# A change to a kernel

A Trainium2 kernel in Tile for eight cores. Each change is traced through the code before it is run; then its result is given, and at the end why.

## The inputs

From the reference program:

~~~python
kernel_name = 'mk_conv_attn_hybrid_d2_conv_nchw256_7828d5'
~~~

The reference program's inputs, by name, type and shape, before any split over the cores:

~~~text
x: bfloat16 [8, 256, 32, 32]
L0_conv_w_qkv: bfloat16 [256, 1536]
L0_conv_b_qkv: bfloat16 [1536]
L0_conv_w_out: bfloat16 [512, 256]
L0_conv_b_out: bfloat16 [256]
L1_attn_W: bfloat16 [256, 256]
L1_ffn_router_w: bfloat16 [8, 256]
L1_ffn_w1: bfloat16 [8, 256, 256]
L1_ffn_b1: bfloat16 [8, 256]
L1_ffn_w2: bfloat16 [8, 256, 256]
L1_ffn_b2: bfloat16 [8, 256]
~~~

## The kernel

This version passes the check below. Parts that the changes do not touch are left out, as marked.

~~~python
import concourse.bass as bass
import concourse.tile as tile
from concourse import mybir
from concourse.libnrt import PhysicalAddress, get_dma_mask_from_physical, logical_to_physical_core_id
F32 = mybir.dt.float32
BF16 = mybir.dt.bfloat16
ACTF = mybir.ActivationFunctionType
ALU = mybir.AluOpType
AX = mybir.AxisListType
GROUPS = [list(range(8))]
def input_shard_spec():
    return {"x": (("core_a", "core_b", "hbm"), None, None, None)}
def make_ident(nc, t):
    nc.gpsimd.memset(t, 0.0)
    nc.gpsimd.affine_select(
        out=t, in_=t, compare_op=ALU.not_equal, fill=1.0, base=0,
        pattern=[[-1, 128]], channel_multiplier=1,
    )
def kernel(tc, ins, outs):
# ... lines 20 to 28 left out
    with tc.tile_pool(name="const", bufs=1) as cp, \
         tc.tile_pool(name="ps", bufs=1, space=bass.MemoryType.PSUM) as pp:
        def big(n, dt=F32):
            return pp.tile([128, 4096 // (4 if dt == F32 else 2)], dt, name=n, tag="big", bufs=3)
        def mm(n, dt=F32):
            return pp.tile([128, 2048 // (4 if dt == F32 else 2)], dt, name=n, tag="mm", bufs=2)
        xT = cp.tile([128, 2, 1024], BF16, name="xT")
        wq = cp.tile([128, 2, 1536], BF16, name="wq")
        bq_st = cp.tile([128, 2, 64], BF16, name="bq_st")
        wz = cp.tile([128, 512], BF16, name="wz")
# ... lines 39 to 50 left out
        ident = cp.tile([128, 128], BF16, name="ident")
        make_ident(nc, ident[:])
        bv = cp.tile([128, 8, 64], BF16, name="bv")
        nc.gpsimd.dma_start(out=bv[:], in_=b_qkv.rearrange("(h t d) -> h t d", h=8, t=3)[:, 2, :].partition_broadcast(128))
        bo = cp.tile([128, 256], BF16, name="bo")
        nc.gpsimd.dma_start(out=bo[:], in_=b_out[:].partition_broadcast(128))
        wo = cp.tile([128, 8, 256], BF16, name="wo")
# ... lines 58 to 60 left out
        Wt = cp.tile([128, 2, 256], BF16, name="Wt")
        nc.sync.dma_start(out=Wt[:], in_=W.rearrange("(k p) d -> p k d", p=128))
        rb_st = cp.tile([128, 2, 256], BF16, name="rb_st")
# ... lines 64 to 66 left out
        b2t = cp.tile([128, 256], BF16, name="b2t")
        nc.gpsimd.memset(b2t[:], 0.0)
        nc.sync.dma_start(out=b2t[0:8, :], in_=b2[:])
        w1t = cp.tile([128, 8, 2, 256], BF16, name="w1t")
        w2t = cp.tile([128, 8, 2, 256], BF16, name="w2t")
        for e0 in range(0, 8, 2):
            nc.sync.dma_start(out=w1t[:, e0:e0 + 2], in_=w1[e0:e0 + 2].rearrange("e (k p) f -> p e k f", p=128))
            nc.sync.dma_start(out=w2t[:, e0:e0 + 2], in_=w2[e0:e0 + 2].rearrange("e (k p) f -> p e k f", p=128))
        neghalf = cp.tile([128, 8], F32, name="neghalf")
        nc.gpsimd.memset(neghalf[:], -0.5)
        rev = cp.tile([128, 4, 8], F32, name="rev")
        for e in range(8):
            nc.gpsimd.memset(rev[:, :, e:e + 1], float(8 - e))
        bqT = cp.tile([128, 24], F32, name="bqT")
        bq8 = cp.tile([128, 1], F32, name="bq8")
        rbT = cp.tile([128, 2, 2, 8], BF16, name="rbT")
        b1T = cp.tile([128, 2, 8], F32, name="b1T")
        ones = cp.tile([128, 128], F32, name="ones")
        nc.gpsimd.memset(ones[:], 1.0)
        half = cp.tile([128, 1], F32, name="half")
        nc.gpsimd.memset(half[:], 0.5)
        ibo = cp.tile([128, 128], BF16, name="ibo")
        nc.gpsimd.memset(ibo[:], 1.0 / 128)
# ... lines 90 to 100 stand in the diff
        k_sb = cp.tile([128, 8, 1024], BF16, name="k_sb")
        v_sb = cp.tile([128, 8, 512], BF16, name="v_sb")
        resT = cp.tile([128, 8, 512], BF16, name="resT")
        Z = cp.tile([128, 9, 8], F32, name="Z")
        shift = cp.tile([128, 1], F32, name="shift")
        sched = tc.manual_schedule(engines={PE, ACT, DVE, POOL})
        sched.__enter__()
        def proj_q(h, on_act=False):
            ps = mm("psq")
            for kc in range(2):
                for hf in range(2):
                    nc.tensor.matmul(ps[hf * 64:hf * 64 + 64, :], lhsT=wq5[:, kc, h, 0, :],
                                     rhs=xT[:, kc, hf * 512:hf * 512 + 512], start=kc == 0, stop=kc == 1)
            if on_act:
                nc.scalar.activation(out=q_sb[:, h, :], in_=ps[:], func=ACTF.Identity, bias=bq8[:], scale=0.125)
            else:
                nc.vector.tensor_scalar(out=q_sb[:, h, :], in0=ps[:], scalar1=bqT[:, 3 * h:3 * h + 1], scalar2=0.125, op0=ALU.add, op1=ALU.mult)
        def proj_k(h, hf):
            ps = mm("psk")
            for kc in range(2):
                for dup in range(2):
                    nc.tensor.matmul(ps[dup * 64:dup * 64 + 64, :], lhsT=wq5[:, kc, h, 1, :],
                                     rhs=xT[:, kc, hf * 512:hf * 512 + 512], start=kc == 0, stop=kc == 1)
            nc.vector.tensor_scalar(out=k_sb[:, h, hf * 512:hf * 512 + 512], in0=ps[:], scalar1=bqT[:, 3 * h + 1:3 * h + 2], scalar2=None, op0=ALU.add)
        def proj_v(jt):
            ps = mm("psv")
            for kc in range(2):
                nc.tensor.matmul(ps[:], lhsT=xT[:, kc, jt * 128:jt * 128 + 128], rhs=wq5[:, kc, :, 2, :], start=kc == 0, stop=kc == 1)
            nc.vector.tensor_tensor(out=v_sb[:, jt, :], in0=ps[:], in1=bv[:].rearrange("p h d -> p (h d)"), op=ALU.add)
        osum = {}
        def obank(c):
            t = osum[c // 2]
            o = (c % 2) * 256
            return (t[:, o:o + 256], t[:, 512 + o:512 + o + 256])
        def opre_a(p):
            t = osum[p] = big("osum")
            for hf in range(2):
                nc.tensor.matmul(t[:, hf * 512:hf * 512 + 512], lhsT=ibo[:], rhs=bo[:].unsqueeze(1).to_broadcast([128, 2, 256]), start=True, stop=False, skip_group_check=True)
        def opre_b(p):
            for c in (2 * p, 2 * p + 1):
                for hf in range(2):
                    nt = hf * 4 + c
                    for kc in range(2):
                        nc.tensor.matmul(obank(c)[hf][:, kc * 128:kc * 128 + 128], lhsT=xT[:, kc, nt * 128:nt * 128 + 128], rhs=ident[:], start=False, stop=False, skip_group_check=True)
        def oheads(p, hs):
            for c in (2 * p, 2 * p + 1):
                for h in hs:
                    for hf in range(2):
                        nc.tensor.matmul(obank(c)[hf], lhsT=resT[hf * 64:hf * 64 + 64, h, c * 128:c * 128 + 128], rhs=wo[hf * 64:hf * 64 + 64, h, :],
                                         start=False, stop=h == H - 1, skip_group_check=True)
        with tc.tile_pool(name="P", bufs=2) as Pp, tc.tile_pool(name="sm", bufs=2) as sp:
            wps = mm("warm")
            for i in range(10):
                nc.tensor.matmul(wps[:], lhsT=wz[:, 0:128], rhs=wz[:], start=True, stop=True)
            tp = mm("tp", BF16)
            nc.tensor.transpose(tp[:, 0:128], bq_st[:].rearrange("p a d -> p (a d)"), ident[:])
            nc.vector.tensor_copy(bqT[:], tp[:, 0:24])
            nc.vector.tensor_scalar(out=bq8[:], in0=bqT[:, 0:1], scalar1=0.125, scalar2=None, op0=ALU.mult)
            Ps, pvs, sct = {}, {}, {}
            zjunk = sp.tile([128, 512], BF16, name="zjunk", bufs=1)
            by_dve = lambda h, jt: 1 <= h <= 6 and jt in (1, 2, 3, 4)
            def qk(s):
# ... lines 163 to 165 left out
                ps = sct[s] = big("pss")
                for hf in range(2):
                    nc.tensor.matmul(ps[:, hf * 512:hf * 512 + 512], lhsT=k_sb[hf * 64:hf * 64 + 64, h, jt * 128:jt * 128 + 128],
                                     rhs=q_sb[hf * 64:hf * 64 + 64, h, :], start=True, stop=True)
# ... lines 170 to 173 left out
            def zsum(s):
                h, jt = divmod(s, 8)
                if by_dve(h, jt):
                    nc.vector.tensor_tensor_reduce(out=zjunk[:], in0=Ps[h][:, jt, 0:512], in1=Ps[h][:, jt, 512:1024], scale=1.0, scalar=0.0,
                                                   op0=ALU.add, op1=ALU.add, accum_out=Z[:, h, jt:jt + 1])
            def pv_scale(h):
                rz = sp.tile([128, 8], F32, name="rz")
                nc.vector.reciprocal(rz[:], Z[:, h, :])
                vs = sp.tile([128, 8, 64], BF16, name="vs")
                nc.vector.tensor_tensor(out=vs[:], in0=v_sb[:, :, h * 64:h * 64 + 64], in1=rz[:].unsqueeze(2).to_broadcast([128, 8, 64]), op=ALU.mult)
                pvs[h] = [vs, None]
            def pv_mm(h, jt, src=None):
                vs = pvs[h][0]
                if jt == 0:
                    pvs[h][1] = mm("pspv")
                acc = pvs[h][1]
                P = src if src is not None else Ps[h]
                for hf in range(2):
                    nc.tensor.matmul(acc[hf * 64:hf * 64 + 64, :], lhsT=vs[:, jt, :], rhs=P[:, jt, hf * 512:hf * 512 + 512],
# ... lines 193 to 197 left out
            def pv_few(h, j0, j1):
                if j0 == 0:
                    pvs[h] = [sp.tile([128, 8, 64], BF16, name="vs"), None]
                vs, n = pvs[h][0], j1 - j0
                rz = sp.tile([128, 8], F32, name="rz")
                nc.vector.reciprocal(rz[:, 0:n], Z[:, h, j0:j1])
                nc.vector.tensor_tensor(out=vs[:, j0:j1], in0=v_sb[:, j0:j1, h * 64:h * 64 + 64], in1=rz[:, 0:n].unsqueeze(2).to_broadcast([128, n, 64]), op=ALU.mult)
# ... lines 205 to 207 left out
            def l1_shift(step):
                if step == 0:
                    sq = sp.tile([128, 512], F32, name="sq", bufs=1)
# ... lines 211 to 213 left out
                if step == 1:
                    ssq = shf["ssq"] = sp.tile([128, 1], F32, name="ssq")
                    nc.vector.tensor_reduce(out=ssq[:], in_=shf["sq"][:], axis=AX.X, op=ALU.add)
                if step == 2:
                    ps = mm("pssq")
                    nc.tensor.matmul(ps[:, 0:1], lhsT=ones[:], rhs=shf["ssq"][:], start=True, stop=True)
                    tot = sp.tile([128, 1], F32, name="tot")
                    nc.vector.tensor_copy(tot[:], ps[:, 0:1])
                    root = sp.tile([128, 1], F32, name="root")
                    nc.gpsimd.tensor_tensor(out=root[:], in0=tot[:], in1=half[:], op=ALU.pow)
                    nc.gpsimd.tensor_scalar(out=shift[:], in0=root[:], scalar1=-3.2, scalar2=0.0, op0=ALU.mult, op1=ALU.add)
            def stage_small():
                tp = mm("tps", BF16)
                for i in range(2):
                    for k in range(2):
                        j = i * 2 + k
                        nc.tensor.transpose(tp[:, j * 128:j * 128 + 128], rb_st[:, i, k * 128:k * 128 + 128], ident[:])
                tpv = tp[:, 0:512].rearrange("p (i k e) -> p i k e", i=2, k=2)
# ... lines 232 to 299 left out
                        pv_few(7, 6, 7)
                        pv_few(7, 7, 8)
                        pv_out(7, parts=2)
                        opre_a(1)
                        oheads(0, [7])
                        opre_b(1)
                        oheads(1, range(8))
        lp = tc.alloc_tile_pool(name="late", bufs=1, reuse_waits="tile")
        t1 = lp.tile([128, 8, 256], F32, name="t1")
        t2 = t1
        xn = lp.tile([128, 8, 258], BF16, name="xn")
# ... lines 311 to 317 stand in the diff
        rs1 = lp.tile([128, 8], F32, name="rs1")
        nm1 = lp.tile([128, 8], F32, name="nm1")
        st2 = lp.tile([128, 8, 2], F32, name="st2")
        rs2 = lp.tile([128, 8], F32, name="rs2")
        nm2 = lp.tile([128, 8], F32, name="nm2")
        RZ = lp.tile([128, 8], F32, name="RZ")
# ... lines 324 to 332 stand in the diff
                ve = sp.tile([128, 2], F32, name="ve")
                nc.vector.tensor_scalar(out=ve[:], in0=st[:, sl, 1], scalar1=eps, scalar2=None, op0=ALU.add)
                nc.gpsimd.tensor_tensor(out=rs[:, sl], in0=ve[:], in1=neghalf[:, 0:2], op=ALU.pow)
            def negmean(st, rs, nm, sl):
                nc.vector.scalar_tensor_tensor(out=nm[:, sl], in0=st[:, sl, 0], scalar=-1.0, in1=rs[:, sl], op0=ALU.mult, op1=ALU.mult)
            def norm_a(dst, src, nm, rs, nt):
                nc.scalar.activation(out=dst, in_=src, func=ACTF.Identity, bias=nm[:, nt:nt + 1], scale=rs[:, nt:nt + 1])
            def norm_v(dst, src, st, rs, nt):
                nc.vector.tensor_scalar(out=dst, in0=src, scalar1=st[:, nt, 0:1], scalar2=rs[:, nt:nt + 1], op0=ALU.subtract, op1=ALU.mult)
            def pos(nt):
                return (nt % 4) * 2 + nt // 4
            def nat(j):
                return (j % 2) * 4 + j // 2
            def stats2(srcs, st, nts):
                b6 = [sp.tile([128, 6], F32, name="b6") for _ in srcs]
                for t, src in zip(b6, srcs):
                    nc.vector.bn_stats(t[:], src)
                for t, nt in zip(b6, nts):
                    nc.vector.bn_aggr(st[:, nt, :], t[:])
            def mid(fast):
                cs = lambda c: slice(c, 8, 4)
                tps, zps = {}, {}
                zps[0] = big("zpa")
                def warm(t, n):
# ... lines 357 to 367 stand in the diff
                    for hf in range(2):
                        for k in range(2):
                            nc.tensor.transpose(tps[c][:, (k * 2 + hf) * 128:(k * 2 + hf) * 128 + 128], xn[:, hf * 4 + c, k * 128:k * 128 + 128], ident[:])
                def xevac(c):
                    nc.vector.tensor_copy(xnT[:, :, c * 256:c * 256 + 256], tps[c][:, 0:512].rearrange("p (k n) -> p k n", k=2))
                def zproj(c):
                    zp = zps[c // 2][:, (c % 2) * 512:(c % 2) * 512 + 512]
                    for d in range(2):
                        for k in range(2):
                            nc.tensor.matmul(zp[:, d * 256:d * 256 + 256], lhsT=Wt[:, k, d * 128:d * 128 + 128], rhs=xnT[:, k, c * 256:c * 256 + 256], start=k == 0 and d == 0, stop=k == 1 and d == 1, skip_group_check=True)
                def zevac(c, act):
                    zp = zps[c // 2][:, (c % 2) * 512:(c % 2) * 512 + 512]
                    o, i = zT[:, :, c * 256:c * 256 + 256], zp.rearrange("p (d n) -> p d n", d=2)
                    if act:
# ... lines 382 to 427 stand in the diff
                for i in range(2):
                    j = 2 * mp + i
                    for k in range(2):
                        nc.tensor.matmul(S[:, i * 512:i * 512 + 512], lhsT=zT[:, k, j * 128:j * 128 + 128], rhs=xnT[:, k, h * 512:h * 512 + 512], start=k == 0, stop=k == 1)
            def s_exp(mp, h):
                nc.scalar.activation(out=PT[:, 2 * mp:2 * mp + 2, h * 512:h * 512 + 512], in_=ss[mp, h][:].rearrange("p (i n) -> p i n", i=2), func=ACTF.Exp, bias=shift[:])
# ... lines 434 to 458 stand in the diff
                if fast:
                    s_all(1, 1)
                y_mm(0, [3])
                if fast:
                    s_all(2, 1)
                    s_all(3, 1)
            def y_out(n0):
                for nt in (n0, n0 + 1):
                    nc.vector.reciprocal(RZ[:, nt:nt + 1], ys[nt][:, 256:257])
                    nc.vector.scalar_tensor_tensor(out=t2[:, nt, :], in0=ys[nt][:, 0:256], scalar=RZ[:, nt:nt + 1], in1=t1[:, nt, :], op0=ALU.mult, op1=ALU.add)
            def y_stats(n0):
                nts = (n0, n0 + 1)
# ... lines 471 to 484 stand in the diff
                        nc.tensor.transpose(tp[:, (k * 2 + i) * 128:(k * 2 + i) * 128 + 128], xbs[GT[g][i0 + i]][:, k * 128:k * 128 + 128], ident[:])
                o, s = xn2T[g][:, :, i0 * 128:i0 * 128 + 256], tp[:, 0:512].rearrange("p (k n) -> p k n", k=2)
                if act:
                    nc.scalar.copy(out=o, in_=s)
                else:
                    nc.vector.tensor_copy(o, s)
            B3 = [128, 4, 8]
            def bc(t):
                return t.unsqueeze(2).to_broadcast(B3)
            rt = {}
            def router_a(g):
                ps = big("psl")
                for i in range(4):
                    for k in range(2):
                        nc.tensor.matmul(ps[:, i * 8:i * 8 + 8], lhsT=xn2T[g][:, k, i * 128:i * 128 + 128], rhs=rbT[:, 0, k, :], start=(i == 0 and k == 0), stop=(i == 3 and k == 1), skip_group_check=True)
                psv = ps[:, 0:32].rearrange("p (t e) -> p t e", t=4)
                m4 = sp.tile([128, 4], F32, name="m4")
                d = sp.tile(B3, F32, name="d")
                nc.vector.tensor_reduce(out=m4[:], in_=psv, axis=AX.X, op=ALU.max)
                nc.vector.tensor_tensor(out=d[:], in0=psv, in1=bc(m4[:]), op=ALU.subtract)
                rt[g] = d
            def router_b(g):
                d = rt[g]
                th = sp.tile(B3, F32, name="th")
                nc.scalar.activation(out=th[:], in_=d[:], func=ACTF.Tanh, scale=0.5)
                key = sp.tile(B3, F32, name="key")
                nc.vector.scalar_tensor_tensor(out=key[:], in0=rev[:], scalar=2e-6, in1=d[:], op0=ALU.mult, op1=ALU.add)
                v8 = sp.tile(B3, F32, name="v8")
                for i in range(4):
                    nc.vector.max(out=v8[:, i, :], in_=key[:, i, :])
                den = sp.tile(B3, F32, name="den")
                nc.vector.tensor_scalar(out=den[:], in0=th[:], scalar1=-1.0, scalar2=1.0, op0=ALU.mult, op1=ALU.add)
                sel = sp.tile(B3, F32, name="sel")
                nc.vector.tensor_tensor(out=sel[:], in0=key[:], in1=v8[:, :, 1:2].to_broadcast(B3), op=ALU.is_ge)
                nc.vector.reciprocal(den[:], den[:])
                E = sp.tile(B3, F32, name="E")
                nc.vector.scalar_tensor_tensor(out=E[:], in0=th[:], scalar=1.0, in1=den[:], op0=ALU.add, op1=ALU.mult)
                s4 = sp.tile([128, 4], F32, name="s4")
                nc.vector.tensor_tensor(out=sel[:], in0=sel[:], in1=E[:], op=ALU.mult)
                nc.vector.tensor_reduce(out=s4[:], in_=E[:], axis=AX.X, op=ALU.add)
                dn = sp.tile([128, 4], F32, name="dn")
                nc.vector.tensor_reduce(out=dn[:], in_=sel[:], axis=AX.X, op=ALU.add)
                nc.vector.scalar_tensor_tensor(out=dn[:], in0=s4[:], scalar=1e-12, in1=dn[:], op0=ALU.mult, op1=ALU.max)
# ... lines 528 to 534 stand in the diff
            def router_d(g):
# ... lines 536 to 544 stand in the diff
                    for k in range(2):
                        nc.tensor.matmul(hp[:, f * 512:f * 512 + 512], lhsT=w1t[:, e, k, f * 128:f * 128 + 128], rhs=xn2T[g][:, k, :], start=k == 0, stop=k == 1)
                for f in range(2):
                    nc.scalar.activation(out=gelu_t(g, e)[:, f, :], in_=hp[:, f * 512:f * 512 + 512], func=ACTF.Gelu, bias=b1T[:, f, e:e + 1])
# ... lines 549 to 565 stand in the diff
                    y_stats(n0)
                for n0 in (0, 4):
# ... lines 568 to 595 stand in the diff
                nc.vector.tensor_reduce(out=f4[:, 1:2], in_=zf, axis=AX.X, op=ALU.min)
                nc.vector.tensor_scalar(out=f4[:, 4:5], in0=f4[:, 0:1], scalar1=1e33, scalar2=None, op0=ALU.is_gt)
                nc.vector.scalar_tensor_tensor(out=f4[:, 5:6], in0=f4[:, 1:2], scalar=1e-26, in1=f4[:, 4:5], op0=ALU.is_lt, op1=ALU.max)
            def check_b():
                nc.vector.tensor_reduce(out=f4[:, 2:3], in_=RZ[:], axis=AX.X, op=ALU.max)
                nc.vector.tensor_reduce(out=f4[:, 3:4], in_=RZ[:], axis=AX.X, op=ALU.min)
                nc.vector.scalar_tensor_tensor(out=f4[:, 6:7], in0=f4[:, 2:3], scalar=1e26, in1=f4[:, 5:6], op0=ALU.is_gt, op1=ALU.max)
                nc.vector.scalar_tensor_tensor(out=f4[:, 7:8], in0=f4[:, 3:4], scalar=1e-33, in1=f4[:, 6:7], op0=ALU.is_lt, op1=ALU.max)
            def check_c():
                ps = mm("psf")
                nc.tensor.matmul(ps[0:1, 0:1], lhsT=f4[:, 7:8], rhs=ones[:, 0:1], start=True, stop=True)
                nc.vector.tensor_copy(flag[:], ps[0:1, 0:1])
            def l0_safe():
                for h in range(H):
                    nmx = sp.tile([128, 8], F32, name="nmx")
                    for jt in range(8):
                        S = big("S0")
                        for hf in range(2):
                            nc.tensor.matmul(S[:, hf * 512:hf * 512 + 512], lhsT=k_sb[hf * 64:hf * 64 + 64, h, jt * 128:jt * 128 + 128],
                                             rhs=q_sb[hf * 64:hf * 64 + 64, h, :], start=True, stop=True)
                        nc.vector.tensor_reduce(out=nmx[:, jt:jt + 1], in_=S[:], axis=AX.X, op=ALU.max, negate=True)
# ... lines 617 to 623 stand in the diff
                        pv_mm(h, jt, PT)
                    pv_out(h)
            def l1_safe():
                for j in range(8):
                    S = big("S1")
                    for hf in range(2):
                        for k in range(2):
# ... lines 631 to 649 stand in the diff
                    opre_b(p)
                    oheads(p, range(8))
                mid(False)
# ... lines 653 to 683 stand in the diff
                        me = arm.pa.phys
                        if rank == 0:
                            total = 0
                            for r in range(1, 8):
                                src = logical_to_physical_core_id(base + r, arm.node_id_4, trn_type="TRN2")
                                total += bin(get_dma_mask_from_physical(src, me)).count("1")
                            tcc.wait_entry_barrier(synchronizes=[every[i][:]])
                            tcc.wait_inc(tcc.sems[i], total, acquire=[every[i][:]])
                        else:
                            dst = logical_to_physical_core_id(base, arm.node_id_4, trn_type="TRN2")
                            pa = PhysicalAddress.from_phys(dst, node_id=arm.node_id_4)
                            tcc.remote_dma(
                                every[i][:, rank - 1], ob[i][:],
# ... lines 697 to 735 stand in the diff
~~~

## The check

Each version is built for the chip and then run in the instruction-level simulator with its race detector on. The run must end, and the outputs must be finite and agree with the reference within bounds. A version can fail by a data race, a semaphore race, a deadlock, NaN or inf, wrong values, a read of memory that it has not written, or a refusal by the build. The simulator fills memory that was never written with NaN and refuses most reads of bytes that still belong to an earlier tile. Tile gives a tile its slot at its first write; tiles of one tag take their slots in the order in which the code first writes them, while other ready work may be reordered; a deadlock over slots is found when the kernel is built.

## Change 1, to the kernel above

~~~diff
--- before.py
+++ after.py
@@ -90,11 +90,11 @@
         cw = [cp.tile([128, 4, 128], BF16, name=f"cw{g}") for g in range(2)]
         for g in range(2):
             nc.gpsimd.memset(cw[g][:], 0.0)
-        PIECES = [(0, 256, (0, 1)), (512, 256, (0, 1)), (256, 256, (0, 1)), (768, 256, (0,)), (768, 256, (1,))]
+        PIECES = [(0, (0, 1), 0), (0, (0, 1), 1), (1, (0, 1), 0), (1, (0,), 1), (1, (1,), 1)]
         GT = [(0, 1, 4, 5), (2, 3, 6, 7)]
         every = []
-        for i, (_, ln, ds) in enumerate(PIECES):
-            ev = cp.tile([128, 7, len(ds), ln], BF16, name=f"every{i}")
+        for i, (_, qs, _) in enumerate(PIECES):
+            ev = cp.tile([128, 7, len(qs), 256], BF16, name=f"every{i}")
             nc.gpsimd.memset(ev[:], 0.0)
             every.append(ev)
         q_sb = cp.tile([128, 8, 512], BF16, name="q_sb")
@@ -311,7 +311,7 @@
         nc.gpsimd.memset(xn[:, :, 256:258], 1.0)
         xnT = lp.tile([128, 2, 1024], BF16, name="xnT")
         zT = lp.tile([128, 2, 1024], BF16, name="zT")
-        PT = lp.tile([128, 8, 1024], BF16, name="PT", tag="PT")
+        PT = lp.tile([128, 8, 1024], BF16, name="PT")
         xn2T = [lp.tile([128, 2, 512], BF16, name=f"xn2T{g}") for g in range(2)]
         u = lp.tile([128, 8, 256], BF16, name="u")
         st1 = lp.tile([128, 8, 2], F32, name="st1")
@@ -324,9 +324,10 @@
         ge = [lp.tile([128, 2, 512], BF16, name=f"ge{e}") for e in range(8)]
         cbc = [lp.tile([128, 8, 512], BF16, name=f"cbc{g}") for g in range(2)]
         cT = [lp.tile([128, 512], BF16, name=f"cT{g}") for g in range(2)]
-        ob = [lp.tile([128, len(ds), ln], BF16, name=f"ob{i}") for i, (_, ln, ds) in enumerate(PIECES)]
+        ob = [lp.tile([128, len(qs), 256], BF16, name=f"ob{i}") for i, (_, qs, _) in enumerate(PIECES)]
+        ge1 = lp.tile([128, 8, 2, 512], BF16, name="geB")
         flag = lp.tile([1, 1], mybir.dt.int32, name="flag")
-        with tc.tile_pool(name="wk", bufs=2) as wp, tc.tile_pool(name="sm1", bufs=4) as sp, \
+        with tc.tile_pool(name="sm1", bufs=2) as sp, \
              tc.tile_pool(name="dr", bufs=1, space=bass.MemoryType.DRAM) as dp:
             cd = [dp.tile([8, 512], BF16, name=f"cd{g}") for g in range(2)]
             def rstd(st, rs, sl, eps):
@@ -357,11 +358,14 @@
                     for i in range(n):
                         nc.tensor.matmul(t[:, 0:512], lhsT=wz[:, 0:128], rhs=wz[:], start=True, stop=True)
                 def st(c):
-                    stats2(obank(c), st1, (c, c + 4))
+                    stats2([t1[:, c, :], t1[:, c + 4, :]], st1, (c, c + 4))
                     rstd(st1, rs1, cs(c), 1e-5)
                 def xnorm(c):
-                    negmean(st1, rs1, nm1, cs(c))
-                    norm_a(xn[:, c, 0:256], t1[:, c, :], nm1, rs1, c)
+                    if c < 2:
+                        negmean(st1, rs1, nm1, cs(c))
+                        norm_a(xn[:, c, 0:256], t1[:, c, :], nm1, rs1, c)
+                    else:
+                        norm_v(xn[:, c, 0:256], t1[:, c, :], st1, rs1, c)
                     norm_v(xn[:, c + 4, 0:256], t1[:, c + 4, :], st1, rs1, c + 4)
                 def xtrans(c):
                     tps[c] = mm("tpa", BF16)
@@ -382,46 +386,47 @@
                         nc.scalar.copy(out=o, in_=i)
                     else:
                         nc.vector.tensor_copy(o, i)
-                def t1copy(p):
-                    for hf in range(2):
-                        n0 = hf * 4 + 2 * p
-                        nc.scalar.copy(out=t1[:, n0:n0 + 2, :], in_=osum[p][:, hf * 512:hf * 512 + 512].rearrange("p (a n) -> p a n", a=2))
-                warm(zps[0], 2)
+                def t1copy(c):
+                    nc.scalar.copy(out=t1[:, c:c + 5:4, :], in_=osum[c // 2][:].rearrange("p (h n) -> p h n", h=2)[:, :, (c % 2) * 256:(c % 2) * 256 + 256])
+                t1copy(0)
+                t1copy(1)
                 st(0)
                 st(1)
-                t1copy(0)
+                warm(zps[0], 2)
                 xnorm(0)
                 xtrans(0)
                 warm(zps[0], 1)
                 xnorm(1)
                 xevac(0)
                 xtrans(1)
+                t1copy(2)
                 st(2)
                 xevac(1)
                 zproj(0)
                 zevac(0, True)
                 zproj(1)
                 zevac(1, True)
+                t1copy(3)
                 st(3)
                 if fast:
-                    s_mm(0, 0)
-                    s_mm(1, 0)
-                t1copy(1)
-                if fast:
-                    s_exp(0, 0)
+                    s_all(0, 0)
+                    s_all(1, 0)
+                y_alloc_b(0)
                 xnorm(2)
                 xtrans(2)
+                if fast:
+                    y_mm(0, [0], (2, 4))
                 xevac(2)
-                if fast:
-                    s_exp(1, 0)
                 xnorm(3)
                 xtrans(3)
-                xevac(3)
                 zps[1] = big("zpb")
                 zproj(2)
                 zevac(2, False)
+                if fast:
+                    y_mm(0, [1], (2, 4))
+                xevac(3)
                 zproj(3)
-                zevac(3, True)
+                zevac(3, False)
             ys, ss = {}, {}
             def s_mm(mp, h):
                 S = ss[mp, h] = big("S")
@@ -434,25 +439,29 @@
             def s_all(mp, h):
                 s_mm(mp, h)
                 s_exp(mp, h)
-            def y_mm(h, mps):
+            def y_mm(h, mps, r=(0, 4)):
                 for mp in mps:
-                    for nt in GT[h]:
+                    for nt in GT[h][r[0]:r[1]]:
                         for j in (2 * mp, 2 * mp + 1):
                             nc.tensor.matmul(ys[nt], lhsT=PT[:, j, pos(nt) * 128:pos(nt) * 128 + 128], rhs=xn[:, nat(j), 0:257], start=j == 0, stop=j == 7)
-            def y_alloc(h):
-                for nt in GT[h][:2]:
-                    ys[nt] = mm("psy")[:, 0:257]
+            def y_alloc_a(h, fast=True):
+                if fast:
+                    for nt in GT[h][:2]:
+                        ys[nt] = mm("psy")[:, 0:257]
+                else:
+                    t = big("psyc")
+                    for i, nt in enumerate(GT[h][:2]):
+                        ys[nt] = t[:, i * 512:i * 512 + 257]
+            def y_alloc_b(h):
                 t = big("psyb")
                 for i, nt in enumerate(GT[h][2:]):
                     ys[nt] = t[:, i * 512:i * 512 + 257]
             def l1_a(fast):
                 if fast:
                     s_all(2, 0)
-                y_alloc(0)
-                y_mm(0, [0])
-                if fast:
                     s_all(3, 0)
-                y_mm(0, [1])
+                y_alloc_a(0, fast)
+                y_mm(0, [0, 1], (0, 2) if fast else (0, 4))
                 if fast:
                     s_all(0, 1)
                 y_mm(0, [2])
@@ -471,14 +480,14 @@
                 stats2([t2[:, nt, :] for nt in nts], st2, nts)
                 rstd(st2, rs2, slice(n0, n0 + 2), 1e-5)
             def resid(nt):
-                nc.gpsimd.tensor_tensor(out=u[:, nt, :], in0=t2[:, nt, :], in1=xbs[nt][:], op=ALU.add)
-            xbs = [lp.tile([128, 256], BF16, name=f"xb{nt}") for nt in range(8)]
+                nc.gpsimd.tensor_tensor(out=u[:, nt, :], in0=t2[:, nt, :], in1=xbs[nt], op=ALU.add)
+            xbs = [zT[:, nt // 4, (nt % 4) * 256:(nt % 4) * 256 + 256] for nt in range(8)]
             def norm2(nt, act):
                 xb = xbs[nt]
                 if act:
-                    norm_a(xb[:], t2[:, nt, :], nm2, rs2, nt)
+                    norm_a(xb, t2[:, nt, :], nm2, rs2, nt)
                 else:
-                    norm_v(xb[:], t2[:, nt, :], st2, rs2, nt)
+                    norm_v(xb, t2[:, nt, :], st2, rs2, nt)
             def trans2(g, i0, tp, act):
                 for i in range(2):
                     for k in range(2):
@@ -528,7 +537,7 @@
                 nc.vector.reciprocal(dn[:], dn[:])
                 nc.vector.tensor_tensor(out=cw[g][:, :, 0:8], in0=sel[:], in1=bc(dn[:]), op=ALU.mult)
             def router_c(g):
-                tp = mm("tpc", BF16)
+                tp = big("tpc", BF16)
                 for i in range(4):
                     nc.tensor.transpose(tp[:, i * 128:i * 128 + 128], cw[g][:, i, :], ident[:])
                 nc.vector.tensor_copy(cT[g][:], tp[:, 0:512])
@@ -536,9 +545,9 @@
                 nc.sync.dma_start(out=cd[g][:], in_=cT[g][0:8, :])
                 for e in range(0, 8, 2):
                     nc.sync.dma_start(out=cbc[g][:, e:e + 2], in_=cd[g][e:e + 2, :].partition_broadcast(128))
-            ge1 = []
+            ya = {}
             def gelu_t(g, e):
-                return ge[e][:] if g == 0 else ge1[0][:, e]
+                return ge[e][:] if g == 0 else ge1[:, e]
             def up(g, e):
                 hp = big("hp")
                 for f in range(2):
@@ -549,17 +558,52 @@
             def scale(g, e):
                 t = gelu_t(g, e)
                 nc.vector.tensor_tensor(out=t, in0=t, in1=cbc[g][:, e, :].unsqueeze(1).to_broadcast([128, 2, 512]), op=ALU.mult)
-            def down(g, q, e, dst, first):
-                for d, ps in dst:
-                    for f in range(2):
-                        nc.tensor.matmul(ps, lhsT=w2t[:, e, f, d * 128:d * 128 + 128], rhs=gelu_t(g, e)[:, f, q * 256:q * 256 + 256],
-                                         start=(e == 0 and f == 0 and d == first), stop=False, skip_group_check=True)
-            def finish(g, q, dst):
-                for d, ps in dst:
-                    for i in range(2):
-                        nt = GT[g][q * 2 + i]
-                        nc.tensor.matmul(ps[:, i * 128:i * 128 + 128], lhsT=u[:, nt, d * 128:d * 128 + 128], rhs=ident[:], start=False, stop=False, skip_group_check=True)
-                    nc.tensor.matmul(ps, lhsT=b2t[:, d * 128:d * 128 + 128], rhs=cT[g][:, q * 256:q * 256 + 256], start=False, stop=True, skip_group_check=True)
+            def down(g, e, d, ps, cols, stop=False):
+                for f in range(2):
+                    nc.tensor.matmul(ps, lhsT=w2t[:, e, f, d * 128:d * 128 + 128], rhs=gelu_t(g, e)[:, f, cols],
+                                     start=False, stop=stop and f == 1, skip_group_check=True)
+            def base(g, d, ps, q0, n):
+                nc.tensor.matmul(ps, lhsT=b2t[:, d * 128:d * 128 + 128], rhs=cT[g][:, q0 * 256:q0 * 256 + n], start=True, stop=False, skip_group_check=True)
+                for i in range(n // 128):
+                    nc.tensor.matmul(ps[:, i * 128:i * 128 + 128], lhsT=u[:, GT[g][q0 * 2 + i], d * 128:d * 128 + 128], rhs=ident[:], start=False, stop=False, skip_group_check=True)
+            ALLC = slice(0, 512)
+            def ob_copy(i, ps):
+                nc.scalar.copy(out=ob[i][:].rearrange("p q n -> p (q n)"), in_=ps)
+            def moe_a(main):
+                for e in range(6, 8):
+                    up(0, e)
+                tpb = [mm("tpb", BF16) for _ in range(2)]
+                for nt in (2, 3, 6, 7):
+                    norm2(nt, False)
+                trans2(1, 0, tpb[0], False)
+                trans2(1, 2, tpb[1], False)
+                for nt in GT[0]:
+                    resid(nt)
+                for e in range(2):
+                    scale(0, e)
+                router_a(1)
+                router_b(1)
+                for e in range(2, 8):
+                    scale(0, e)
+                for nt in GT[1]:
+                    resid(nt)
+                ya[0] = mm("ya")
+                base(0, 0, ya[0][:], 0, 512)
+                for e in range(8):
+                    down(0, e, 0, ya[0][:], ALLC, e == 7)
+                    if e == 7:
+                        ob_copy(0, ya[0][:])
+                    up(1, e)
+                    if e == 3:
+                        router_c(1)
+                        router_d(1)
+                for e in range(8):
+                    scale(1, e)
+                if main:
+                    ya[1] = mm("ya")
+                base(0, 1, ya[1][:], 0, 512)
+                for e in range(8):
+                    down(0, e, 1, ya[1][:], ALLC, e == 7)
             def tail(main):
                 for n0 in (0, 4):
                     y_out(n0)
@@ -568,28 +612,30 @@
                     negmean(st2, rs2, nm2, slice(n0, n0 + 1))
                     norm2(n0, True)
                     norm2(n0 + 1, False)
-                y_alloc(1)
+                y_alloc_a(1, main)
+                y_alloc_b(1)
                 y_mm(1, range(3))
                 tpa, tpb = big("tpa", BF16), big("tpb", BF16)
                 trans2(0, 0, tpa, True)
                 trans2(0, 2, tpb, False)
                 y_mm(1, [3])
                 router_a(0)
+                y_out(6)
                 router_b(0)
+                up(0, 0)
+                up(0, 1)
+                router_c(0)
+                router_d(0)
                 y_out(2)
-                y_out(6)
-                up(0, 0)
                 if main:
                     check_b()
                     check_c()
-                up(0, 1)
-                router_c(0)
-                if main:
-                    rvs.append(nc.values_load(flag[0:1, 0:1], min_val=0, max_val=128))
+                y_stats(6)
                 y_stats(2)
-                y_stats(6)
-                for e in range(2, 6):
-                    up(0, e)
+                up(0, 2)
+                up(0, 3)
+                up(0, 4)
+                up(0, 5)
             def check_a():
                 zf = Z[:, 0:8].rearrange("p a b -> p (a b)")
                 nc.vector.tensor_reduce(out=f4[:, 0:1], in_=zf, axis=AX.X, op=ALU.max)
@@ -617,7 +663,7 @@
                         nc.scalar.activation(out=PT[:, jt, :], in_=S[:], func=ACTF.Exp, bias=nmx[:, jt:jt + 1], accum_out=Z[:, h, jt:jt + 1])
                     rz = sp.tile([128, 8], F32, name="rzs")
                     nc.vector.reciprocal(rz[:], Z[:, h, :])
-                    vs = wp.tile([128, 8, 64], BF16, name="vss", bufs=1)
+                    vs = u[:, 0:2, :].rearrange("p a (b d) -> p (a b) d", d=64)
                     nc.vector.tensor_tensor(out=vs[:], in0=v_sb[:, :, h * 64:h * 64 + 64], in1=rz[:].unsqueeze(2).to_broadcast([128, 8, 64]), op=ALU.mult)
                     pvs[h] = [vs, None]
                     for jt in range(8):
@@ -631,19 +677,20 @@
                             nc.tensor.matmul(S[:, hf * 512:hf * 512 + 512], lhsT=xnT[:, k, j * 128:j * 128 + 128], rhs=zT[:, k, hf * 512:hf * 512 + 512], start=k == 0, stop=k == 1)
                     nmx = sp.tile([128, 1], F32, name="nmx1")
                     nc.vector.tensor_reduce(out=nmx[:], in_=S[:], axis=AX.X, op=ALU.max, negate=True)
-                    Pn = wp.tile([128, 1024], BF16, name="Pn", bufs=1)
+                    Pn = u[:, 4:8, :].rearrange("p a n -> p (a n)")
                     nc.scalar.activation(out=Pn[:], in_=S[:], func=ACTF.Exp, bias=nmx[:])
                     tp = mm("tpp", BF16)
                     for m in range(8):
                         nc.tensor.transpose(tp[:, m * 128:m * 128 + 128], Pn[:, m * 128:m * 128 + 128], ident[:])
                     nc.vector.tensor_copy(PT[:, :, j * 128:j * 128 + 128], tp[:].rearrange("p (m n) -> p m n", m=8))
             f4 = lp.tile([128, 8], F32, name="f4")
-            rvs = []
             mid(True)
             check_a()
             l1_a(True)
             tail(True)
-            with tc.If(rvs[0] != 0, preferred_fallthrough_block=True):
+            moe_a(True)
+            rv = nc.values_load(flag[0:1, 0:1], min_val=0, max_val=128)
+            with tc.If(rv != 0, preferred_fallthrough_block=True):
                 l0_safe()
                 for p in range(2):
                     opre_a(p)
@@ -653,31 +700,12 @@
                 l1_safe()
                 l1_a(False)
                 tail(False)
-            router_d(0)
-            for nt in (2, 3, 6, 7):
-                norm2(nt, False)
-            for nt in GT[0]:
-                resid(nt)
-            up(0, 6)
-            tpb = mm("tpb", BF16)
-            trans2(1, 0, tpb, False)
-            up(0, 7)
-            tpb = mm("tpb", BF16)
-            trans2(1, 2, tpb, False)
-            router_a(1)
-            for e in range(2):
-                scale(0, e)
-            router_b(1)
-            for nt in GT[1]:
-                resid(nt)
-            for e in range(2, 8):
-                scale(0, e)
+                moe_a(False)
             sched.__exit__(None, None, None)
-            ge1.append(lp.tile([128, 8, 2, 512], BF16, name="ge1", tag="PT"))
             ov = out.rearrange("b (d p) h w -> p b d (h w)", p=128)
             with tc.collective(replica_groups=GROUPS, shared_outs=[ev[:] for ev in every], sems=len(PIECES)) as tcc:
                 def send(i):
-                    n0, ln, ds = PIECES[i]
+                    g, qs, d = PIECES[i]
                     for arm in tc.SwitchCoreId([mybir.EngineType.Pool]):
                         rank = arm.logical % 8
                         base = arm.logical - rank
@@ -697,39 +725,27 @@
                                 remote_sem=tcc.sems[i], pid=pa.pnc, routing_id=pa.rid,
                                 dma_engine_mask=get_dma_mask_from_physical(me, dst),
                             )
-                    for j, d in enumerate(ds):
-                        eng = nc.sync if d == 0 else nc.scalar
-                        eng.dma_start(out=ov[:, 0, d, n0:n0 + ln], in_=ob[i][:, j, :])
-                        eng.dma_start(out=ov[:, 1:8, d, n0:n0 + ln], in_=every[i][:, :, j, :])
+                    for j, q in enumerate(qs):
+                        n0 = g * 256 + q * 512
+                        eng = nc.sync if j == 0 else nc.scalar
+                        eng.dma_start(out=ov[:, 0, d, n0:n0 + 256], in_=ob[i][:, j, :])
+                        eng.dma_start(out=ov[:, 1:8, d, n0:n0 + 256], in_=every[i][:, :, j, :])
                 with tc.manual_schedule(engines={PE, ACT, DVE}):
-                    def piece(i, dsts, g, q):
-                        finish(g, q, dsts)
-                        for j, (d, ps) in enumerate(dsts):
-                            nc.scalar.copy(out=ob[i][:, j, :], in_=ps)
+                    def piece(i, ps):
+                        ob_copy(i, ps)
                         send(i)
-                    def both(t):
-                        return [(0, t[:, 0:256]), (1, t[:, 256:512])]
-                    ya = both(mm("ya"))
+                    send(0)
+                    piece(1, ya[1][:])
+                    yc = mm("yc")
+                    base(1, 0, yc[:], 0, 512)
+                    yd = big("yd")
+                    for q in range(2):
+                        base(1, 1, yd[:, q * 512:q * 512 + 256], q, 256)
                     for e in range(8):
-                        down(0, 0, e, ya, 0)
-                        up(1, e)
-                        if e == 3:
-                            router_c(1)
-                            router_d(1)
-                    piece(0, ya, 0, 0)
-                    for e in range(8):
-                        scale(1, e)
-                    ya = both(mm("ya"))
-                    for e in range(8):
-                        down(0, 1, e, ya, 0)
-                    piece(1, ya, 0, 1)
-                    ya = both(mm("ya"))
-                    for e in range(8):
-                        down(1, 0, e, ya, 0)
-                    piece(2, ya, 1, 0)
-                    for d in range(2):
-                        ya = [(d, mm("yc")[:, 0:256])]
+                        down(1, e, 0, yc[:], ALLC, e == 7)
+                    piece(2, yc[:])
+                    for q in range(2):
                         for e in range(8):
-                            down(1, 1, e, ya, d)
-                        piece(3 + d, ya, 1, 1)
+                            down(1, e, 1, yd[:, q * 512:q * 512 + 256], slice(q * 256, q * 256 + 256), e == 7)
+                        piece(3 + q, yd[:, q * 512:q * 512 + 256])
         lp.release()
~~~

### Trace

**1. Diff, hunk by hunk.**
- `PIECES` becomes (g, qs, d); `every` is still [128, 7, len(qs), 256].
- `PT` loses its tag. `geB` (16 KiB) is a tile of its own. `ob` keeps its shape, pool `wk` is gone, `sm1` goes from 4 to 2 bufs.
- `mid`: osum is copied to `t1` first and statistics read `t1`; `xnorm` of c=2,3 moves to VectorE; part of `y_mm` and `y_alloc_b(0)` move in.
- `y_alloc` splits into a and b; the slow path takes tag "big".
- `xbs` become views of `zT`; `tpc` moves from mm to big.
- `down`, `base`, `ob_copy` and `moe_a` are new or reshaped; `tail` is reordered.
- `vss` and `Pn` become views of `u`.
- `values_load` and the If move after `moe_a(True)`; the collective holds five new pieces.

**2. SBUF space, near the limit, in bytes per partition.** Const, printed tiles:
- xT 4096, wq 6144, bq_st 256, wz 1024, ident 256, bv 1024, bo 512, wo 4096, Wt 1024, rb_st 1024, b2t 512, w1t and w2t 16384: 36352.
- Small tiles about 1216, cw 2048, every 4×7168 or 28672 (three of 7168, two of 3584).
- q_sb 8192 (8×512×2), k_sb 16384, v_sb 8192, resT 8192, Z and shift 320: total 109568.

Late: t1 8192, xn 4128, xnT 4096, zT 4096, PT 16384, xn2T 4096, u 4096, statistics about 288, ge 16384, cbc 16384, cT 2048, ob 4096, geB 16384, flag and f4 64. Sum 100736.

`sm1`: seven [128,4,8] F32 tags of 128 bytes and about eight of 32, doubled: 2304. Total about 212608. The Trainium skill's SBUF page puts usable space at about 208 KiB, 212992. It fits by a few hundred bytes. Lines 39 to 50, 58 to 60 and 64 to 66 are left out and could hold a tile, so this closes only on the printed lines.

**3. Do two `sm1` buffers starve a tag?** `stats2` makes two `b6`, writes both, then reads both: exactly two. `ve`, `d` and `key` have one live each per call; `rt[g]` is consumed by `router_b(g)` before the next `router_a`. Two suffice.

**4. `t1copy(c)`.** c=3: `t1[:, 3:8:4, :]` is rows 3 and 7. The source columns (c%2)*256 of both halves are `obank(3)`. Shapes [128,2,256] match. `st(c)` reads rows c and c+4, and every `t1copy(c)` precedes its `st(c)`. `xnorm(2)` and `xnorm(3)` use `st1` and `rs1`, both written; `nm1` columns 2, 3, 6, 7 have no printed reader left.

**5. Can `mid(True)` run out of big slots (three)?** osum[0], osum[1] and zpa fill them. ScalarE order is t1copy 0, 1, the two `norm_a`, t1copy 2, zevac 0, 1, t1copy 3, s_exp. So S(0,0) takes osum[0]'s slot after t1copy(1). S(1,0) and psyb take the slots freed by zevac(1) and t1copy(3). zpb takes S(0,0)'s after its exp. None of these releases waits on later TensorE work. psyb then stays held, and S(2,0) onward cycles in the other two.

VectorE has xevac(2), xnorm(3), zevac(2), xevac(3), zevac(3). TensorE has xtrans(3), zproj(2), y_mm, zproj(3). zproj(2) needs xevac(2); xevac(3) needs xtrans(3), which needs xnorm(3); zproj(3) needs xevac(3). There is no cycle.

**6. Does the early `y_mm(0,[0],(2,4))` read unwritten bytes?** nt = 4, 5 give pos 1 and 3, columns 128:256 and 384:512, inside half 0 written by `s_exp(0,0)`. The xn rows are nat(0)=0 and nat(1)=4, from `xnorm(0)`. For mp=1 they are rows 1 and 5 and PT rows 2, 3. `l1_a` then adds nt 0, 1 for mp 0, 1, and all four for mp 2, 3. Each nt gets j = 0..7 once, start at 0, each in its own bank. Closed, the last mp being `y_mm(0, [3])`.

**7. `zT` as `xbs`.** The views cover 2×4 blocks of 256 without overlap. The last `s_mm`, of `s_all(3, 1)`, precedes `norm2` in code, so Tile orders the overwrite. `l1_safe` reads `zT` after `mid(False)` has rewritten it, and `tail(False)` overwrites it afterwards. `resid` reads all eight views inside `moe_a`, before the If.

**8. `tail` and PSUM.** With main, psy takes both mm slots until `y_out(2)`, which comes before `check_c`'s `psf`. `router_c(0)` now uses big, so it does not want an mm slot ahead of `y_out(2)`. `tpc` in BF16 is 4096 bytes and the transposes fill the first 1024. `y_out(6)` frees psyb before the ups. `check_b` reads RZ after y_out 0, 4, 6 and 2: complete.

**9. `moe_a(True)` and the held `ya[1]`.** mm: tpb0, tpb1, ya[0], ya[1]. Each tpb is evacuated by `trans2` in VectorE order before `base` needs it. `ya[1]` stays live across the If, so the If has one mm slot. There, `tps` are evacuated one by one, `pspv` per head, `tpp` per j, and tpb0 before tpb1. `ya[0]` is drained by `ob_copy(0)`. psy would need two at once, and `y_alloc_a(h, False)` sends it to big. The `tail(False)` big tiles are psyc, psyb and tpa; tpb takes tpa's slot after its copy. No starvation.

**10. Accumulation.** In one form that the PSUM page gives, the first matmul issued in a bank clears the bits over the bank, and later groups on disjoint columns open without. `base` opens with `start=True` over its `n` columns; every later one is `start=False`. `yd` has its two groups in columns 0 and 512, separate banks, so the second start cannot clear the first. `ya[1]` in the If opens again with `start=True`, replacing the main result.

**11. Views of `u`.** `vs` is 2×256 seen as [8,64], `Pn` is 4×256 = 1024 wide. In the If, main's `base(0, 1)` read `u` earlier, and `moe_a(False)` runs `resid` on all eight nt before its `base` and the later `base(1, ...)`. Successive heads reusing `vs` are ordered as overwrite after read. ScalarE and VectorE write bf16 to SBUF, which is legal.

**12. Output indices.** GT[1] = (2,3,6,7): columns 0:256 are rows 256:512, columns 256:512 are 768:1024. `n0 = g * 256 + q * 512` gives 256 and 768. Pieces 0 to 4 map to (g0,d0), (g0,d1), (g1,d0), (g1,d1,q0), (g1,d1,q1), and `piece(3 + q, ...)` agrees. `send`'s own `base` is local and does not disturb the function. `ob[0]` is written in `moe_a` before `send(0)`; the semaphore lines are unchanged.

**13. Weighing.** No printed line gives a race, a cycle or a wrong index. The chief doubt is the SBUF total, a few hundred bytes under the limit with lines unseen; a refusal by the build would come first. The riskiest new access is `ya[1]` held across the If, closed by `y_alloc_a(h, False)` in `l1_a` and `tail` and `tp = big("tpc", BF16)`. A pass is expected.

Verdict before the run: it passes the check (chance of passing: 76 in 100).

### Result

The version passed the check.

## Why change 1 passed

A near version deadlocked:

~~~text
concourse.bass_interp.DeadlockException: Deadlock detected!
Tile tpc_1333 (needed by I-1334, InstMatmult from kernel.py::537) is waiting for a slot of tag 'mm' of pool 'ps' (bufs=2); all of that tag's slots are held by psy_1231, psy_1232.
If the tiles on a line above must be live at the same time, raise bufs= for their tag or give some of them another tag.
Core 0, ins I-1335, InstMatmult from kernel.py::537 deadlocked waiting for instruction I-1334, InstMatmult from kernel.py::537 to start in instruction I-1335
Core 0, ins I-1336, InstMatmult from kernel.py::537 deadlocked waiting for instruction I-1335, InstMatmult from kernel.py::537 to start in instruction I-1336
[cut]
~~~

From that version to this one (the hunks that bear on the fault; 8 others are left out):

~~~diff
--- before.py
+++ after.py
@@ -445,7 +445,12 @@
                         for j in (2 * mp, 2 * mp + 1):
                             nc.tensor.matmul(ys[nt], lhsT=PT[:, j, pos(nt) * 128:pos(nt) * 128 + 128], rhs=xn[:, nat(j), 0:257], start=j == 0, stop=j == 7)
-            def y_alloc_a(h):
-                for nt in GT[h][:2]:
-                    ys[nt] = mm("psy")[:, 0:257]
+            def y_alloc_a(h, fast=True):
+                if fast:
+                    for nt in GT[h][:2]:
+                        ys[nt] = mm("psy")[:, 0:257]
+                else:
+                    t = big("psyc")
+                    for i, nt in enumerate(GT[h][:2]):
+                        ys[nt] = t[:, i * 512:i * 512 + 257]
             def y_alloc_b(h):
                 t = big("psyb")
@@ -533,5 +538,5 @@
                 nc.vector.tensor_tensor(out=cw[g][:, :, 0:8], in0=sel[:], in1=bc(dn[:]), op=ALU.mult)
             def router_c(g):
-                tp = mm("tpc", BF16)
+                tp = big("tpc", BF16)
                 for i in range(4):
                     nc.tensor.transpose(tp[:, i * 128:i * 128 + 128], cw[g][:, i, :], ident[:])
@@ -603,5 +613,5 @@
                     norm2(n0, True)
                     norm2(n0 + 1, False)
-                y_alloc_a(1)
+                y_alloc_a(1, main)
                 y_alloc_b(1)
                 y_mm(1, range(3))
~~~

The easiest place to break is `router_c(0)` in `tail`. `psy` for nt 2 and 3 fills both `mm` slots until `y_out(2)`, and the change puts `router_c(0)` ahead of `y_out(2)`. In the old kernel `y_out(2)` came before `router_c(0)`, so `tp = mm("tpc", BF16)` was safe there.

The near version kept `mm`; no hunk shown moves `router_c(0)` or `y_out(2)`, so the new order is taken to be its order too. Its message says `tpc_1333` waits for an `mm` slot held by `psy_1231` and `psy_1232`. The rest of the cycle is read from the code. `y_out(2)` frees those slots on VectorE, but in the manually ordered stream it stands behind `nc.vector.tensor_copy(cT[g][:], tp[:, 0:512])`, which needs the transposes into `tpc`. The call is likely that of `tail(True)`, where `psy` can hold both slots.

The passing version has `tp = big("tpc", BF16)`. In `tail(True)` the three `big` slots turn over without `y_out(2)`: `y_out(6)`, earlier on VectorE, frees `psyb`, and the gelu activations free `hp`.

The rule, stated by the message, is that a tile waits for a slot of its tag. The order comes from `manual_schedule` and the code.

A second risk is `ya[1]` held across the If, leaving `psy` one slot. `y_alloc_a(0, fast)` in `l1_a` and `y_alloc_a(1, main)` in `tail` avoid it with `big("psyc")`; a version without that alone was not run.

The trace in hindsight. Step 8 decided it: `psy` keeps both `mm` slots until `y_out(2)`, and `tpc` no longer asks for one. It did not spell out the VectorE order that closes the cycle in the near version. Step 9 covers the same shortage inside the If.

Step 2 could count only the printed lines. Its sum recounts to 109568 + 100736 + 2304 = 212608 bytes, a few hundred below about 208 KiB, and the result settles that the build finds room. Step 12 passes over the semaphore lines as unchanged, which the printed code and diff bear out; the simulator run raises no fault there, which settles nothing about the chip.

To carry over. When a change moves a PSUM tile's first write ahead of the read that frees the slots of its tag, list who holds those slots and check whether the freeing instruction stands, on its in-order engine, behind one that needs the new tile.
